# Deeper layer-norm pipeline in the first chunk: four rotating statistics banks, a rescheduled tensor and vector prologue, and a reshaped phase-1 chunk loop

A Trainium2 kernel in raw Bass, reviewed for correctness before it was run.

## The reference

~~~python
import numpy as np
import jax
import jax.numpy as jnp
def _softmax(x, axis=-1):
    return jax.nn.softmax(x, axis=axis)
def _gelu(x):
    return jax.nn.gelu(x, approximate=True)
def _silu(x):
    return jax.nn.silu(x)
def _sigmoid(x):
    return jax.nn.sigmoid(x)
def _layernorm(x, axis=-1, eps=1e-05):
    m = jnp.mean(x, axis=axis, keepdims=True)
    v = jnp.var(x, axis=axis, keepdims=True)
    return (x - m) / jnp.sqrt(v + eps)
def _scatter_add(tgt, idx, src, axis=0):
    return tgt.at[idx].add(src)
def _segment_sum(src, seg, n):
    return jax.ops.segment_sum(src, seg, n)
kernel_name = 'mk_adj_preln_d2_adj_r2_4e5a16'
def setup_inputs(seed: int=0):
    np.random.seed(seed)
    _w = jnp.asarray
    def _rec_inputs():
        import jax
        import jax.numpy as jnp
        _gk = jax.random.key(seed)
        x = -0.000929 + 1 * jax.random.normal(jax.random.fold_in(_gk, 1), (8192, 128), jnp.float32)
        _w = (1.0 + jnp.arange(8192, dtype=jnp.float32)) ** (-0.5)
        _w = _w / _w.mean()
        _pij = jnp.clip(0.000488281 * _w[:, None] * _w[None, :], 0.0, 1.0)
        _a = jax.random.uniform(jax.random.fold_in(_gk, 2), (8192, 8192)) < _pij
        _a = jnp.logical_or(_a, jnp.eye(8192, dtype=bool))
        _af = _a.astype(jnp.float32)
        _af = _af * jax.random.uniform(jax.random.fold_in(_gk, 3), (8192, 8192), jnp.float32, 0.05, 1)
        adj = _af
        return (x, adj)
    x, adj = _rec_inputs()
    def _L0_gnn_setup():
        import jax, jax.numpy as jnp
        import numpy as np
        CUTOFF = 0.5
        key = jax.random.key(seed)
        k_z, k_d, k_w, k_mu, k_sg = jax.random.split(key, 5)
        N, D_IN, D_OUT = (4096, 128, 128)
        z = jax.random.normal(k_z, (N, D_IN), dtype=jnp.float32)
        dist_matrix = jax.random.uniform(k_d, (N, N), dtype=jnp.float32)
        W = jax.random.normal(k_w, (D_IN, D_OUT), dtype=jnp.float32)
        B = jnp.zeros((D_OUT,), dtype=jnp.float32)
        mu = jax.random.normal(k_mu, (1,), dtype=jnp.float32)
        sigma = jax.random.normal(k_sg, (1,), dtype=jnp.float32)
        return {'z': z, 'dist_matrix': dist_matrix, 'W': W, 'B': B, 'mu': mu, 'sigma': sigma}
    _L0_gnn_all = _L0_gnn_setup()
    _L0_gnn_in = {k: v for k, v in _L0_gnn_all.items() if k in ('W', 'B', 'mu', 'sigma')}
    del _L0_gnn_all
    def _L1_gnn_setup():
        import jax, jax.numpy as jnp
        import numpy as np
        N = 4096
        C_IN = 128
        C_OUT = 128
        key = jax.random.key(seed)
        k1, k2, k3, k4 = jax.random.split(key, 4)
        x = jax.random.normal(k1, (N, C_IN), dtype=jnp.float32)
        adj = jax.random.uniform(k2, (N, N), dtype=jnp.float32)
        mask = jax.random.uniform(k3, (N, N), dtype=jnp.float32)
        W = jax.random.normal(k4, (C_OUT, C_IN), dtype=jnp.float32) * (1.0 / np.sqrt(C_IN))
        return {'x': x, 'adj': adj, 'mask': mask, 'W': W}
    _L1_gnn_all = _L1_gnn_setup()
    _L1_gnn_in = {k: v for k, v in _L1_gnn_all.items() if k in ('W',)}
    del _L1_gnn_all
    return {'x': x, 'adj': adj, 'L0_gnn_W': _L0_gnn_in['W'], 'L0_gnn_B': _L0_gnn_in['B'], 'L0_gnn_mu': _L0_gnn_in['mu'], 'L0_gnn_sigma': _L0_gnn_in['sigma'], 'L1_gnn_W': _L1_gnn_in['W']}
def reference(x, adj, L0_gnn_W, L0_gnn_B, L0_gnn_mu, L0_gnn_sigma, L1_gnn_W):
    import jax
    import jax.numpy as jnp
    def _L0_gnn_ref(z, dist_matrix, W, B, mu, sigma):
        import jax, jax.numpy as jnp
        import numpy as np
        CUTOFF = 0.5
        N = dist_matrix.shape[0]
        h = z @ W + B
        mask = (dist_matrix < CUTOFF) & ~jnp.eye(N, dtype=bool)
        r = jnp.where(mask, dist_matrix, 1.0)
        sens = jnp.exp(-(1.0 / r - 1.0 / mu[0]) ** 2 / (2.0 * sigma[0] ** 2))
        S = jnp.where(mask, sens, 0.0)
        return S @ h
    def _L1_gnn_ref(x, adj, mask, W):
        import jax, jax.numpy as jnp
        import numpy as np
        N = 4096
        C_IN = 128
        C_OUT = 128
        n = adj.shape[0]
        adj_eff = adj * mask + jnp.eye(n, dtype=adj.dtype)
        h = jnp.einsum('nc,oc->no', x, W)
        return jnp.matmul(adj_eff, h)
    h = jnp.maximum(_layernorm(x, axis=-1), 0.0)
    x = x + _L0_gnn_ref(h, adj, L0_gnn_W, L0_gnn_B, L0_gnn_mu, L0_gnn_sigma)
    h = jnp.maximum(_layernorm(x, axis=-1), 0.0)
    x = x + _L1_gnn_ref(h, adj, adj, L1_gnn_W)
    return x
_drawn_inputs = setup_inputs
def setup_inputs(seed=0):
    import zlib
    import numpy as np
    out = dict(_drawn_inputs(seed))
    spreads = {'L0_gnn_B': (0.0, 0.8)}
    factors = {'L0_gnn_W': 7.581}
    for name, (base, spread) in spreads.items():
        noise = np.random.default_rng([zlib.crc32(name.encode()), seed]).standard_normal(out[name].shape)
        drawn = base * np.exp(spread * noise) if base else spread * noise
        out[name] = jnp.asarray(drawn.astype(out[name].dtype))
    for name, factor in factors.items():
        out[name] = (out[name] * factor).astype(out[name].dtype)
    return out
~~~

## The kernel before

This version passed the check below.

~~~python
from contextlib import ExitStack
import concourse.bass as bass
from concourse import mybir
ALU = mybir.AluOpType
ACT = mybir.ActivationFunctionType
F32 = mybir.dt.float32
P = 128
D = 128
N = 8192
CHUNK = 512
NC = N // CHUNK
G = CHUNK // P
TILE = G * CHUNK
GROUP = 4
NG = NC // GROUP
A_RING = 4
S_RING = 8
Q_RING = 2
DIAG = CHUNK + P
LN_EPS = 1e-5
CUTOFF = 0.5
TINY = 2.0 ** -60
def order_of(s):
    with_l2, without = iter(range(GROUP * s)), iter(range(GROUP * s, NC))
    n = GROUP * s
    return [next(with_l2) if (i + 1) * n // NC > i * n // NC else next(without) for i in range(NC)]
ORDER = [order_of(s) for s in range(NG)]
L2_BASE = [sum(GROUP * GROUP * r for r in range(s)) for s in range(NG + 1)]
L2_RANK = [[sum(J < GROUP * s for J in ORDER[s][:i]) for i in range(NC + 1)] for s in range(NG)]
PH1 = NC * NC
PH2_N = [NC - GROUP * s for s in range(NG)]
PH2_BASE = [GROUP * sum(PH2_N[:s]) for s in range(NG)]
def l2_before(s, c, i):
    return L2_BASE[s] + (c - GROUP * s) * (GROUP * s) + L2_RANK[s][i]
def l2_before_back(s, c, i, back):
    if i >= back:
        return l2_before(s, c, i - back)
    if isinstance(c, int):
        return l2_before((c - 1) // GROUP, c - 1, i - back + NC) if c else 0
    return l2_before(s, c - 1, i - back + NC)
def ph2_before(s, c, k):
    return PH2_BASE[s] + (c - GROUP * s) * PH2_N[s] + k
def phase1_chunks(eng, body):
    for s in range(NG):
        if s:
            body(s, GROUP * s)
        with eng.Fori(GROUP * s + 1, GROUP * (s + 1)) as c:
            body(s, c)
def phase2_pairs(eng, body, pair0_apart=True, last_apart=False):
    for s in range(NG):
        lo, hi = GROUP * s, GROUP * (s + 1)
        if (s == 0 and pair0_apart) or (s == NG - 1 and last_apart):
            for c in range(lo, hi, 2):
                body(s, c)
        else:
            with eng.Fori(lo // 2, hi // 2) as half:
                body(s, half * 2)
def gnn_program(nc, xT, adjT, W0, B0, mu, sigma, W1T, outT):
    with ExitStack() as ctx:
        def sb(name, shape):
            return ctx.enter_context(nc.sbuf_tensor(name, shape, F32))
        def bank(name):
            return ctx.enter_context(nc.psum_tensor(name, [P, CHUNK], F32))
        def sem(name):
            return ctx.enter_context(nc.semaphore(name))
        acc_dram = nc.dram_tensor("acc_dram", [D, N], F32).ap()
        a_ring = sb("a_ring", [P, A_RING * TILE + CHUNK])
        s_ring = sb("s_ring", [P, S_RING * TILE + CHUNK])
        q_ring = sb("q_ring", [P, Q_RING * TILE])
        h1 = sb("h1", [P, NC * G, D])
        h2 = sb("h2", [P, NC * G, D])
        x_buf = [sb(f"x_buf{n}", [D, CHUNK]) for n in range(2)]
        centred_buf = [sb(f"centred_buf{n}", [D, CHUNK]) for n in range(3)]
        square_buf = [sb(f"square_buf{n}", [D, CHUNK]) for n in range(2)]
        rstd_buf = [sb(f"rstd_buf{n}", [D, CHUNK]) for n in range(2)]
        normed_buf = [sb(f"normed_buf{n}", [D, CHUNK]) for n in range(2)]
        acc_buf = square_buf[1]
        acc_in = rstd_buf
        out_buf = normed_buf
        bias_rows = sb("bias_rows", [P, D])
        w0 = sb("w0", [D, D])
        w1 = sb("w1", [D, D])
        mean_of = sb("mean_of", [D, D])
        eye_strip = sb("eye_strip", [P, (2 * GROUP - 1) * P])
        small = sb("small", [P, 16])
        mu_c, sigma_c, inv_mu, neg_2c, var2, inv_var2, neg_k, c_sq, exp_bias, tiny_c, eps_c = (
            small[:, n:n + 1] for n in range(11))
        p_l1 = bank("p_l1")
        p_l2 = [bank("p_l2a"), bank("p_l2b")]
        p_stat = [bank("p_stat0"), bank("p_stat1")]
        p_proj = [bank("p_proj0"), bank("p_proj1")]
        a_loaded = [sem(f"a_loaded{n}") for n in range(A_RING)]
        x_loaded = [sem("x_loaded0"), sem("x_loaded1")]
        weights_loaded = sem("weights_loaded")
        params_loaded = sem("params_loaded")
        param_step = sem("param_step")
        strip_zeroed = sem("strip_zeroed")
        strip_ready = sem("strip_ready")
        diag_marked = sem("diag_marked")
        premasked = sem("premasked")
        ln_done = sem("ln_done")
        recip_done = sem("recip_done")
        squared = sem("squared")
        sens_done = sem("sens_done")
        s_used = sem("s_used")
        q_ready = sem("q_ready")
        q_used = sem("q_used")
        x1_added = sem("x1_added")
        acc_added = sem("acc_added")
        acc_stored = sem("acc_stored")
        mean_done = sem("mean_done")
        centred = sem("centred")
        dev_squared = sem("dev_squared")
        var_done = sem("var_done")
        log_var_done = sem("log_var_done")
        rstd_done = sem("rstd_done")
        normed = sem("normed")
        projected = sem("projected")
        h_ready = sem("h_ready")
        sq2_ready = sem("sq2_ready")
        eye_added = sem("eye_added")
        final_done = sem("final_done")
        acc_loaded = [sem("acc_loaded0"), sem("acc_loaded1")]
        out_stored = [sem("out_stored0"), sem("out_stored1")]
        def a_tile(slot):
            return a_ring[:, slot * TILE:(slot + 1) * TILE]
        def s_tile(slot):
            return s_ring[:, slot * TILE:(slot + 1) * TILE]
        def q_tile(slot):
            return q_ring[:, slot * TILE:(slot + 1) * TILE]
        def diagonal(ring, slot):
            v = ring[:, slot * TILE:slot * TILE + G * DIAG]
            return v.rearrange("p (g n) -> p g n", g=G)[:, :, 0:P]
        def eye_if_diagonal(J, c, s):
            first = c * P + (GROUP - 1 - J) * P
            return eye_strip[:, bass.ds(first, P)].unsqueeze(1).to_broadcast([P, G, P])
        def adj_tile(c, J):
            return adjT[bass.ds(c * NC + J, 1), :, :].rearrange("t p n -> p (t n)")
        def columns(dram, c):
            return dram[:, bass.ds(c * CHUNK, CHUNK)]
        block = ctx.enter_context(nc.Block())
        @block.sync
        def _(sp):
            def load_tile(s, c, i):
                J, t = ORDER[s][i], c * NC + i
                if not (isinstance(c, int) and t < A_RING):
                    n = l2_before_back(s, c, i, A_RING - 1)
                    if not isinstance(n, int):
                        sp.compute_val(n)
                    sp.wait_ge(premasked, t - A_RING + 1)
                    if not (isinstance(n, int) and n == 0):
                        sp.wait_ge(q_ready, n)
                sp.dma_start(a_tile(i % A_RING), adj_tile(c, J)).then_inc(a_loaded[i % A_RING], 16)
            def load_x(n):
                if n >= 2:
                    sp.wait_ge(centred, n - 1)
                sp.dma_start(x_buf[n % 2][:, :], columns(xT, n)).then_inc(x_loaded[n % 2], 16)
            load_x(0)
            sp.dma_start(mu_c, mu.partition_broadcast(P)).then_inc(params_loaded, 16)
            sp.dma_start(sigma_c, sigma.partition_broadcast(P)).then_inc(params_loaded, 16)
            load_tile(0, 0, 0)
            sp.dma_start(w0[:, :], W0).then_inc(weights_loaded, 16)
            sp.dma_start(w1[:, :], W1T).then_inc(weights_loaded, 16)
            sp.dma_start(bias_rows[:, :], B0.partition_broadcast(P)).then_inc(weights_loaded, 16)
            load_x(1)
            for i in range(1, NC):
                load_tile(0, 0, i)
                if 2 <= i:
                    load_x(i)
            def chunk(s, c):
                for i in range(NC):
                    load_tile(s, c, i)
                    if i == 3:
                        sp.wait_ge(centred, c + NC - 1)
                        sp.dma_start(x_buf[0][:, :], columns(xT, c - 1)).then_inc(x_loaded[0], 16)
                    if i == 9:
                        sp.wait_ge(acc_added, c)
                        sp.dma_start(columns(acc_dram, c - 1), acc_buf[:, :]).then_inc(acc_stored, 16)
            phase1_chunks(sp, chunk)
            sp.wait_ge(centred, 2 * NC - 1)
            sp.dma_start(x_buf[0][:, :], columns(xT, NC - 1)).then_inc(x_loaded[0], 16)
            def load_tile2(s, c, k):
                n = ph2_before(s, c, k)
                if isinstance(n, int) and n < A_RING:
                    sp.wait_ge(premasked, PH1 + n - A_RING + 1)
                    sp.wait_ge(q_ready, l2_before(NG - 1, NC - 1, NC + n - A_RING + 1))
                else:
                    sp.wait_ge(sq2_ready, n - A_RING + 1)
                sp.dma_start(a_tile(k % A_RING), adj_tile(c, GROUP * s + k)).then_inc(
                    a_loaded[k % A_RING], 16)
            def pair(s, c0):
                for c in (c0, c0 + 1):
                    for k in range(PH2_N[s]):
                        load_tile2(s, c, k)
                        if isinstance(c, int) and c == 0 and k == 9:
                            sp.wait_ge(acc_added, NC)
                            sp.dma_start(columns(acc_dram, NC - 1), acc_buf[:, :]).then_inc(
                                acc_stored, 16)
            phase2_pairs(sp, pair)
        @block.tensor
        def _(pe):
            def l1(s, c, i):
                J, t = ORDER[s][i], c * NC + i
                if isinstance(c, int) and c == 0:
                    pe.wait_ge(h_ready, J + 1)
                elif i == 0:
                    pe.wait_ge(x1_added, c)
                pe.wait_ge(sens_done, t + 1)
                for g in range(G):
                    last = pe.matmul(p_l1[:, :], h1[:, J * G + g, :],
                                     s_tile(i % S_RING)[:, g * CHUNK:(g + 1) * CHUNK],
                                     start=(i == 0 and g == 0), stop=(i == NC - 1 and g == G - 1))
                last.then_inc(s_used, 1)
            def l2(s, c, i):
                J, r = ORDER[s][i], L2_RANK[s][i]
                if r == 0:
                    pe.wait_ge(acc_added, c)
                pe.wait_ge(h_ready, NC + J + 1)
                pe.wait_ge(q_ready, l2_before(s, c, i) + 1)
                for g in range(G):
                    last = pe.matmul(p_l2[0][:, :], h2[:, J * G + g, :],
                                     q_tile(r % Q_RING)[:, g * CHUNK:(g + 1) * CHUNK],
                                     start=(r == 0 and g == 0),
                                     stop=(r == GROUP * s - 1 and g == G - 1))
                last.then_inc(q_used, 1)
            def mean(n, b):
                if not (isinstance(n, int) and n < 2):
                    pe.wait_ge(rstd_done, n if b is None else n - 1)
                b = b or 0
                pe.matmul(p_stat[b][:, :], mean_of[:, :], x_buf[b][:, :], start=True,
                          stop=True).then_inc(mean_done, 1)
            def variance(n, b):
                pe.wait_ge(dev_squared, n + 1)
                pe.matmul(p_stat[b][:, :], mean_of[:, :], square_buf[b][:, :], start=True,
                          stop=True).then_inc(var_done, 1)
            def project(n, b, w, apart):
                pe.wait_ge(normed, n + 1)
                if not (isinstance(n, int) and n < 2):
                    pe.wait_ge(h_ready, n - 1 if apart else n)
                for g in range(G):
                    last = pe.matmul(p_proj[b][:, g * P:(g + 1) * P],
                                     normed_buf[b][:, g * P:(g + 1) * P], w[:, :],
                                     start=True, stop=True)
                last.then_inc(projected, 1)
            pe.wait_ge(param_step, 2)
            for m in range(NC):
                pe.wait_ge(x_loaded[m % 2], 16 * (m // 2 + 1))
                mean(m, m % 2)
                if m >= 3:
                    l1(0, 0, m - 3)
                variance(m, m % 2)
                if m == 2:
                    pe.wait_ge(weights_loaded, 48)
                if m >= 2:
                    project(m - 2, m % 2, w0, True)
            l1(0, 0, NC - 3)
            project(NC - 2, 0, w0, True)
            project(NC - 1, 1, w0, True)
            l1(0, 0, NC - 2)
            l1(0, 0, NC - 1)
            def chunk(s, c):
                for i in range(NC):
                    l1(s, c, i)
                    if i == 0:
                        mean(c + NC - 1, None)
                    if ORDER[s][i] < GROUP * s:
                        l2(s, c, i)
                    if i == 3:
                        variance(c + NC - 1, 0)
                    if i == 6:
                        project(c + NC - 1, 0, w1, False)
            phase1_chunks(pe, chunk)
            def l2_rest(s, c, par, k):
                J, n = GROUP * s + k, ph2_before(s, c, k)
                if isinstance(c, int) and c == 0:
                    pe.wait_ge(h_ready, NC + J + 1)
                if k < GROUP:
                    pe.wait_ge(eye_added, c * GROUP + k + 1)
                else:
                    pe.wait_ge(sq2_ready, n + 1)
                slot = (par * PH2_N[s] + k) % S_RING
                for g in range(G):
                    last = pe.matmul(p_l2[1 - par][:, :], h2[:, J * G + g, :],
                                     s_tile(slot)[:, g * CHUNK:(g + 1) * CHUNK],
                                     start=(k == 0 and g == 0),
                                     stop=(k == PH2_N[s] - 1 and g == G - 1))
                last.then_inc(s_used, 1)
            def pair(s, c0):
                for par in range(2):
                    c = c0 + par
                    if isinstance(c, int) and c == 1:
                        pe.wait_ge(acc_added, NC)
                    if not (isinstance(c, int) and c < 2):
                        pe.wait_ge(final_done, c - 1)
                    for k in range(PH2_N[s]):
                        if isinstance(c, int) and c == 0 and k == 0:
                            pe.wait_ge(x1_added, NC)
                            mean(2 * NC - 1, None)
                        l2_rest(s, c, par, k)
                        if isinstance(c, int) and c == 0:
                            if k == 1:
                                variance(2 * NC - 1, 0)
                            if k == 6:
                                project(2 * NC - 1, 0, w1, False)
            phase2_pairs(pe, pair)
        @block.vector
        def _(dve):
            steps = [0]
            def small_step(instruction):
                steps[0] += 1
                instruction.then_inc(param_step, 1)
                dve.wait_ge(param_step, steps[0])
            dve.memset(eye_strip[:, :], 0.0).then_inc(strip_zeroed, 1)
            small_step(dve.memset(tiny_c, TINY))
            small_step(dve.memset(mean_of[:, :], 1.0 / D))
            small_step(dve.memset(eps_c, LN_EPS))
            dve.wait_ge(params_loaded, 32)
            small_step(dve.reciprocal(inv_mu, mu_c))
            small_step(dve.tensor_scalar(neg_2c, inv_mu, -2.0, None, ALU.mult))
            small_step(dve.tensor_tensor(var2, sigma_c, sigma_c, ALU.mult))
            small_step(dve.tensor_scalar(var2, var2, 2.0, None, ALU.mult))
            small_step(dve.reciprocal(inv_var2, var2))
            small_step(dve.tensor_scalar(neg_k, inv_var2, -1.0, None, ALU.mult))
            small_step(dve.tensor_tensor(c_sq, inv_mu, inv_mu, ALU.mult))
            small_step(dve.tensor_tensor(exp_bias, c_sq, neg_k, ALU.mult))
            dve.wait_ge(strip_ready, 1)
            def premask(s, c, i):
                J, t = ORDER[s][i], c * NC + i
                dve.wait_ge(a_loaded[i % A_RING], 16 * (c * (NC // A_RING) + i // A_RING + 1))
                if GROUP * s <= J < GROUP * (s + 1):
                    d = diagonal(a_ring, i % A_RING)
                    dve.tensor_tensor(d, d, eye_if_diagonal(J, c, s), ALU.add).then_inc(diag_marked, 1)
                    dve.wait_ge(diag_marked, c * GROUP + J - GROUP * s + 1)
                if not (isinstance(c, int) and t < S_RING):
                    dve.wait_ge(s_used, t - S_RING + 1)
                dve.scalar_tensor_tensor(out=s_tile(i % S_RING), in0=a_tile(i % A_RING), scalar=CUTOFF,
                                         in1=a_tile(i % A_RING), op0=ALU.is_lt,
                                         op1=ALU.mult).then_inc(premasked, 1)
            def square(t, slot):
                dve.wait_ge(recip_done, t + 1)
                v = s_tile(slot)
                dve.scalar_tensor_tensor(out=v, in0=v, scalar=neg_2c, in1=v, op0=ALU.add,
                                         op1=ALU.mult).then_inc(squared, 1)
            def centre(n, b, cb):
                dve.wait_ge(mean_done, n + 1)
                dve.tensor_tensor(centred_buf[cb][:, :], x_buf[b][:, :], p_stat[b][:, :],
                                  ALU.subtract).then_inc(centred, 1)
            def norm_relu(n, b, cb, apart):
                dve.wait_ge(rstd_done, n + 1)
                if not (isinstance(n, int) and n < 2):
                    dve.wait_ge(projected, n - 1 if apart else n)
                dve.scalar_tensor_tensor(out=normed_buf[b][:, :], in0=centred_buf[cb][:, :], scalar=0.0,
                                         in1=rstd_buf[b][:, :], op0=ALU.max,
                                         op1=ALU.mult).then_inc(normed, 1)
            def keep_h1(n):
                dve.wait_ge(projected, n + 1)
                if n == 0:
                    dve.wait_ge(weights_loaded, 48)
                dve.tensor_tensor(h1[:, n * G:(n + 1) * G, :],
                                  p_proj[n % 2][:, :].rearrange("p (g n) -> p g n", g=G),
                                  bias_rows[:, :].unsqueeze(1).to_broadcast([P, G, D]),
                                  ALU.add).then_inc(h_ready, 1)
            def keep_h2(c):
                dve.wait_ge(projected, c + NC + 1)
                dve.tensor_copy(h2[:, bass.ds(c * G, G), :],
                                p_proj[0][:, :].rearrange("p (g n) -> p g n", g=G)).then_inc(h_ready, 1)
            def add_x1(c):
                dve.wait_ge(s_used, (c + 1) * NC)
                dve.wait_ge(x_loaded[0], 16 * (c + NC // 2 + 1))
                dve.tensor_tensor(x_buf[0][:, :], p_l1[:, :], x_buf[0][:, :],
                                  ALU.add).then_inc(x1_added, 1)
            def add_acc(s, c, l2_tiles):
                dve.wait_ge(x1_added, c + 1)
                if not (isinstance(c, int) and c == 0):
                    dve.wait_ge(acc_stored, 16 * c)
                if s == 0:
                    dve.tensor_copy(acc_buf[:, :], x_buf[0][:, :]).then_inc(acc_added, 1)
                else:
                    dve.wait_ge(q_used, l2_tiles)
                    dve.tensor_tensor(acc_buf[:, :], p_l2[0][:, :], x_buf[0][:, :],
                                      ALU.add).then_inc(acc_added, 1)
            for i in range(NC):
                premask(0, 0, i)
                centre(i, i % 2, i % 3)
                if i >= 2:
                    square(i - 2, (i - 2) % S_RING)
                    norm_relu(i - 2, i % 2, (i - 2) % 3, True)
                if i >= 3:
                    keep_h1(i - 3)
            norm_relu(NC - 2, 0, (NC - 2) % 3, True)
            keep_h1(NC - 3)
            norm_relu(NC - 1, 1, (NC - 1) % 3, True)
            keep_h1(NC - 2)
            keep_h1(NC - 1)
            def chunk(s, c):
                before = (c - 1) // GROUP if isinstance(c, int) else s
                for i in range(NC):
                    premask(s, c, i)
                    if i == 3:
                        add_x1(c - 1)
                    square(c * NC + i - 2, (i - 2) % S_RING)
                    if i == 4:
                        add_acc(before, c - 1, l2_before(s, c, 0))
                    if i == 5:
                        centre(c + NC - 1, 0, 0)
                    if i == 9:
                        norm_relu(c + NC - 1, 0, 0, False)
                    if i == 11:
                        keep_h2(c - 1)
            phase1_chunks(dve, chunk)
            square(PH1 - 2, (NC - 2) % S_RING)
            square(PH1 - 1, (NC - 1) % S_RING)
            add_x1(NC - 1)
            add_acc(NG - 1, NC - 1, L2_BASE[NG])
            centre(2 * NC - 1, 0, 0)
            norm_relu(2 * NC - 1, 0, 0, False)
            keep_h2(NC - 1)
            def finish(s, c, c0, par):
                dve.wait_ge(s_used, PH1 + ph2_before(s, c, PH2_N[s]))
                dve.wait_ge(acc_loaded[par], 8 * c0 + 16)
                if not (isinstance(c0, int) and c0 == 0):
                    dve.wait_ge(out_stored[par], 8 * c0)
                dve.tensor_tensor(out_buf[par][:, :], p_l2[1 - par][:, :], acc_in[par][:, :],
                                  ALU.add).then_inc(final_done, 1)
            def pair(s, c0):
                for par in range(2):
                    finish(s, c0 + par, c0, par)
            phase2_pairs(dve, pair)
        @block.scalar
        def _(act):
            act.preload_act_table_set("natural_log_exp_and_others")
            act.wait_ge(param_step, 3)
            def log(c, i):
                act.wait_ge(premasked, c * NC + i + 1)
                v = s_tile(i % S_RING)
                act.activation(v, v, ACT.Ln, bias=tiny_c).then_inc(ln_done, 1)
            def reciprocal(t, slot):
                act.wait_ge(ln_done, t + 1)
                v = s_tile(slot)
                act.activation(v, v, ACT.Exp, scale=-1.0).then_inc(recip_done, 1)
            def sensitivity(t, slot):
                act.wait_ge(squared, t + 1)
                v = s_tile(slot)
                act.activation(v, v, ACT.Exp, bias=exp_bias, scale=neg_k).then_inc(sens_done, 1)
            def rstd(n, b, apart):
                act.wait_ge(var_done, n + 1)
                if not (isinstance(n, int) and n < 2):
                    act.wait_ge(normed, n - 1 if apart else n)
                act.activation(rstd_buf[b][:, :], p_stat[b][:, :], ACT.Ln,
                               bias=eps_c).then_inc(log_var_done, 1)
                act.wait_ge(log_var_done, n + 1)
                act.activation(rstd_buf[b][:, :], rstd_buf[b][:, :], ACT.Exp,
                               scale=-0.5).then_inc(rstd_done, 1)
            for i in range(NC):
                log(0, i)
                if i >= 1:
                    reciprocal(i - 1, (i - 1) % S_RING)
                    rstd(i - 1, (i - 1) % 2, True)
                if i == 2:
                    act.wait_ge(param_step, 11)
                if i >= 2:
                    sensitivity(i - 2, (i - 2) % S_RING)
            rstd(NC - 1, 1, True)
            def chunk(s, c):
                for i in range(NC):
                    log(c, i)
                    reciprocal(c * NC + i - 1, (i - 1) % S_RING)
                    sensitivity(c * NC + i - 2, (i - 2) % S_RING)
                    if i == 8:
                        rstd(c + NC - 1, 0, False)
            phase1_chunks(act, chunk)
            reciprocal(PH1 - 1, (NC - 1) % S_RING)
            sensitivity(PH1 - 2, (NC - 2) % S_RING)
            sensitivity(PH1 - 1, (NC - 1) % S_RING)
            def pair(s, c0):
                for par in range(2):
                    c = c0 + par
                    for k in range(PH2_N[s]):
                        n = ph2_before(s, c, k)
                        slot = (par * PH2_N[s] + k) % S_RING
                        act.wait_ge(a_loaded[k % A_RING],
                                    16 * (PH1 // A_RING + 1 + k // A_RING)
                                    + (16 // A_RING) * (PH2_BASE[s] + (c - GROUP * s) * PH2_N[s]))
                        act.wait_ge(s_used, PH1 + n - S_RING + 1)
                        act.activation(s_tile(slot), a_tile(k % A_RING),
                                       ACT.Square).then_inc(sq2_ready, 1)
                        if isinstance(c, int) and c == 0 and k == 7:
                            rstd(2 * NC - 1, 0, False)
            phase2_pairs(act, pair)
        @block.gpsimd
        def _(pool):
            pool.wait_ge(strip_zeroed, 1)
            eye = eye_strip[:, (GROUP - 1) * P:GROUP * P]
            pool.affine_select(out=eye, in_=eye, compare_op=ALU.not_equal, fill=1.0, base=0,
                               pattern=[[-1, P]], channel_multiplier=1).then_inc(strip_ready, 1)
            def square_deviation(n, b, cb, apart):
                pool.wait_ge(centred, n + 1)
                if not (isinstance(n, int) and n < 2):
                    pool.wait_ge(var_done, n - 1 if apart else n)
                pool.tensor_tensor(square_buf[b][:, :], centred_buf[cb][:, :], centred_buf[cb][:, :],
                                   ALU.mult).then_inc(dev_squared, 1)
            for n in range(NC):
                square_deviation(n, n % 2, n % 3, True)
            def square_adj(s, c, i):
                n, r = l2_before(s, c, i), L2_RANK[s][i]
                pool.wait_ge(a_loaded[i % A_RING], 16 * (c * (NC // A_RING) + i // A_RING + 1))
                if not (isinstance(n, int) and n < Q_RING):
                    pool.wait_ge(q_used, n - Q_RING + 1)
                a = a_tile(i % A_RING)
                pool.tensor_tensor(q_tile(r % Q_RING), a, a, ALU.mult).then_inc(q_ready, 1)
            def chunk(s, c):
                for i in range(NC):
                    if i == 6:
                        square_deviation(c + NC - 1, 0, 0, False)
                    if ORDER[s][i] < GROUP * s:
                        square_adj(s, c, i)
            phase1_chunks(pool, chunk)
            def load_acc(c, par, finished):
                pool.wait_ge(acc_stored, 16 * (c + 1))
                if finished is not None:
                    pool.wait_ge(final_done, finished)
                pool.dma_start(acc_in[par][:, :], columns(acc_dram, c)).then_inc(acc_loaded[par], 16)
            def store_out(c, par):
                pool.wait_ge(final_done, c + 1)
                pool.dma_start(columns(outT, c), out_buf[par][:, :]).then_inc(out_stored[par], 16)
            def add_eye(s, c, par):
                for k in range(GROUP):
                    if isinstance(c, int) and c == 0 and k == 2:
                        square_deviation(2 * NC - 1, 0, 0, False)
                    pool.wait_ge(sq2_ready, ph2_before(s, c, k) + 1)
                    d = diagonal(s_ring, (par * PH2_N[s] + k) % S_RING)
                    pool.tensor_tensor(d, d, eye_if_diagonal(GROUP * s + k, c, s),
                                       ALU.add).then_inc(eye_added, 1)
            def pair(s, c0):
                for par in range(2):
                    c = c0 + par
                    add_eye(s, c, par)
                    if isinstance(c, int) and c == 0:
                        pool.wait_ge(normed, 2 * NC)
                        load_acc(0, 0, None)
                        load_acc(1, 1, None)
                        continue
                    store_out(c - 1, 1 - par)
                    if not (isinstance(c, int) and c == NC - 1):
                        load_acc(c + 1, 1 - par, c)
            phase2_pairs(pool, pair, last_apart=True)
            store_out(NC - 1, 1)
            for par in range(2):
                pool.wait_ge(out_stored[par], 16 * (NC // 2))
def kernel(x, adj, L0_gnn_W, L0_gnn_B, L0_gnn_mu, L0_gnn_sigma, L1_gnn_W):
    import numpy as np
    import concourse.bacc as bacc
    from concourse.bass_utils import run_bass_kernel_spmd
    tiles = np.asarray(adj).reshape(NC, CHUNK, NC, G, P).transpose(0, 2, 4, 3, 1)
    arrays = {
        "xT": np.ascontiguousarray(np.asarray(x).T),
        "adjT": np.ascontiguousarray(tiles).reshape(NC * NC, P, TILE),
        "W0": np.ascontiguousarray(L0_gnn_W),
        "B0": np.ascontiguousarray(L0_gnn_B),
        "mu": np.ascontiguousarray(L0_gnn_mu),
        "sigma": np.ascontiguousarray(L0_gnn_sigma),
        "W1T": np.ascontiguousarray(np.asarray(L1_gnn_W).T),
    }
    nc = bacc.Bacc("TRN2", target_bir_lowering=False, num_devices=1)
    args = [nc.dram_tensor(name, a.shape, mybir.dt.from_np(a.dtype), kind="ExternalInput").ap()
            for name, a in arrays.items()]
    outT = nc.dram_tensor("outT", (D, N), F32, kind="ExternalOutput").ap()
    gnn_program(nc, *args, outT)
    r = run_bass_kernel_spmd(nc, [arrays], core_ids=[0])
    return np.ascontiguousarray(r.results[0]["outT"].T)
~~~

## The change

The prologue computes the first layer norm and projection for all 16 column blocks while the first adjacency chunk streams through. The change lets the tensor engine issue each mean one block ahead of the previous variance. It rotates the statistics through four PSUM banks, one of them the phase-2 accumulator `p_l2[1]`, which is idle in phase 1. Projection, `keep_h1` and the first-layer matmuls move later by one or two steps so that the tensor engine waits less. Chunk 1 is also emitted outside the hardware loop, as the first chunk of each later group already was.

~~~diff
--- before.py
+++ after.py
@@ -41,11 +41,11 @@
 def ph2_before(s, c, k):
     return PH2_BASE[s] + (c - GROUP * s) * PH2_N[s] + k
 def phase1_chunks(eng, body):
     for s in range(NG):
-        if s:
-            body(s, GROUP * s)
-        with eng.Fori(GROUP * s + 1, GROUP * (s + 1)) as c:
+        first = max(1, GROUP * s)
+        body(s, first)
+        with eng.Fori(first + 1, GROUP * (s + 1)) as c:
             body(s, c)
 def phase2_pairs(eng, body, pair0_apart=True, last_apart=False):
     for s in range(NG):
         lo, hi = GROUP * s, GROUP * (s + 1)
@@ -86,9 +86,9 @@
         mu_c, sigma_c, inv_mu, neg_2c, var2, inv_var2, neg_k, c_sq, exp_bias, tiny_c, eps_c = (
             small[:, n:n + 1] for n in range(11))
         p_l1 = bank("p_l1")
         p_l2 = [bank("p_l2a"), bank("p_l2b")]
-        p_stat = [bank("p_stat0"), bank("p_stat1")]
+        p_stat = [bank("p_stat0"), bank("p_stat1"), bank("p_stat2"), p_l2[1]]
         p_proj = [bank("p_proj0"), bank("p_proj1")]
         a_loaded = [sem(f"a_loaded{n}") for n in range(A_RING)]
         x_loaded = [sem("x_loaded0"), sem("x_loaded1")]
         weights_loaded = sem("weights_loaded")
@@ -223,16 +223,21 @@
                                      start=(r == 0 and g == 0),
                                      stop=(r == GROUP * s - 1 and g == G - 1))
                 last.then_inc(q_used, 1)
             def mean(n, b):
-                if not (isinstance(n, int) and n < 2):
-                    pe.wait_ge(rstd_done, n if b is None else n - 1)
+                if b is None:
+                    pe.wait_ge(rstd_done, n)
+                elif n >= 4:
+                    pe.wait_ge(rstd_done, n - 3)
+                if b is not None:
+                    pe.wait_ge(x_loaded[b], 16 * (n // 2 + 1))
+                sb_ = 0 if b is None else n % 4
                 b = b or 0
-                pe.matmul(p_stat[b][:, :], mean_of[:, :], x_buf[b][:, :], start=True,
+                pe.matmul(p_stat[sb_][:, :], mean_of[:, :], x_buf[b][:, :], start=True,
                           stop=True).then_inc(mean_done, 1)
-            def variance(n, b):
+            def variance(n, b, stat):
                 pe.wait_ge(dev_squared, n + 1)
-                pe.matmul(p_stat[b][:, :], mean_of[:, :], square_buf[b][:, :], start=True,
+                pe.matmul(p_stat[stat][:, :], mean_of[:, :], square_buf[b][:, :], start=True,
                           stop=True).then_inc(var_done, 1)
             def project(n, b, w, apart):
                 pe.wait_ge(normed, n + 1)
                 if not (isinstance(n, int) and n < 2):
@@ -242,32 +247,31 @@
                                      normed_buf[b][:, g * P:(g + 1) * P], w[:, :],
                                      start=True, stop=True)
                 last.then_inc(projected, 1)
             pe.wait_ge(param_step, 2)
-            for m in range(NC):
-                pe.wait_ge(x_loaded[m % 2], 16 * (m // 2 + 1))
-                mean(m, m % 2)
+            mean(0, 0)
+            for m in range(NC + 3):
+                if m + 1 < NC:
+                    mean(m + 1, (m + 1) % 2)
+                if m >= 5:
+                    l1(0, 0, m - 5)
+                if m < NC:
+                    variance(m, m % 2, m % 4)
+                if m == 3:
+                    pe.wait_ge(weights_loaded, 48)
                 if m >= 3:
-                    l1(0, 0, m - 3)
-                variance(m, m % 2)
-                if m == 2:
-                    pe.wait_ge(weights_loaded, 48)
-                if m >= 2:
-                    project(m - 2, m % 2, w0, True)
-            l1(0, 0, NC - 3)
-            project(NC - 2, 0, w0, True)
-            project(NC - 1, 1, w0, True)
-            l1(0, 0, NC - 2)
-            l1(0, 0, NC - 1)
+                    project(m - 3, (m - 3) % 2, w0, True)
+            for i in (NC - 2, NC - 1):
+                l1(0, 0, i)
             def chunk(s, c):
                 for i in range(NC):
                     l1(s, c, i)
                     if i == 0:
                         mean(c + NC - 1, None)
                     if ORDER[s][i] < GROUP * s:
                         l2(s, c, i)
                     if i == 3:
-                        variance(c + NC - 1, 0)
+                        variance(c + NC - 1, 0, 0)
                     if i == 6:
                         project(c + NC - 1, 0, w1, False)
             phase1_chunks(pe, chunk)
             def l2_rest(s, c, par, k):
@@ -298,9 +302,9 @@
                             mean(2 * NC - 1, None)
                         l2_rest(s, c, par, k)
                         if isinstance(c, int) and c == 0:
                             if k == 1:
-                                variance(2 * NC - 1, 0)
+                                variance(2 * NC - 1, 0, 0)
                             if k == 6:
                                 project(2 * NC - 1, 0, w1, False)
             phase2_pairs(pe, pair)
         @block.vector
@@ -340,11 +344,11 @@
                 dve.wait_ge(recip_done, t + 1)
                 v = s_tile(slot)
                 dve.scalar_tensor_tensor(out=v, in0=v, scalar=neg_2c, in1=v, op0=ALU.add,
                                          op1=ALU.mult).then_inc(squared, 1)
-            def centre(n, b, cb):
+            def centre(n, b, cb, stat):
                 dve.wait_ge(mean_done, n + 1)
-                dve.tensor_tensor(centred_buf[cb][:, :], x_buf[b][:, :], p_stat[b][:, :],
+                dve.tensor_tensor(centred_buf[cb][:, :], x_buf[b][:, :], p_stat[stat][:, :],
                                   ALU.subtract).then_inc(centred, 1)
             def norm_relu(n, b, cb, apart):
                 dve.wait_ge(rstd_done, n + 1)
                 if not (isinstance(n, int) and n < 2):
@@ -380,17 +384,17 @@
                     dve.tensor_tensor(acc_buf[:, :], p_l2[0][:, :], x_buf[0][:, :],
                                       ALU.add).then_inc(acc_added, 1)
             for i in range(NC):
                 premask(0, 0, i)
-                centre(i, i % 2, i % 3)
+                centre(i, i % 2, i % 3, i % 4)
                 if i >= 2:
                     square(i - 2, (i - 2) % S_RING)
                     norm_relu(i - 2, i % 2, (i - 2) % 3, True)
-                if i >= 3:
-                    keep_h1(i - 3)
-            norm_relu(NC - 2, 0, (NC - 2) % 3, True)
-            keep_h1(NC - 3)
-            norm_relu(NC - 1, 1, (NC - 1) % 3, True)
+                if i >= 4:
+                    keep_h1(i - 4)
+            for n in (NC - 2, NC - 1):
+                norm_relu(n, n % 2, n % 3, True)
+                keep_h1(n - 2)
             keep_h1(NC - 2)
             keep_h1(NC - 1)
             def chunk(s, c):
                 before = (c - 1) // GROUP if isinstance(c, int) else s
@@ -401,9 +405,9 @@
                     square(c * NC + i - 2, (i - 2) % S_RING)
                     if i == 4:
                         add_acc(before, c - 1, l2_before(s, c, 0))
                     if i == 5:
-                        centre(c + NC - 1, 0, 0)
+                        centre(c + NC - 1, 0, 0, 0)
                     if i == 9:
                         norm_relu(c + NC - 1, 0, 0, False)
                     if i == 11:
                         keep_h2(c - 1)
@@ -411,9 +415,9 @@
             square(PH1 - 2, (NC - 2) % S_RING)
             square(PH1 - 1, (NC - 1) % S_RING)
             add_x1(NC - 1)
             add_acc(NG - 1, NC - 1, L2_BASE[NG])
-            centre(2 * NC - 1, 0, 0)
+            centre(2 * NC - 1, 0, 0, 0)
             norm_relu(2 * NC - 1, 0, 0, False)
             keep_h2(NC - 1)
             def finish(s, c, c0, par):
                 dve.wait_ge(s_used, PH1 + ph2_before(s, c, PH2_N[s]))
@@ -441,34 +445,34 @@
             def sensitivity(t, slot):
                 act.wait_ge(squared, t + 1)
                 v = s_tile(slot)
                 act.activation(v, v, ACT.Exp, bias=exp_bias, scale=neg_k).then_inc(sens_done, 1)
-            def rstd(n, b, apart):
+            def rstd(n, b, stat, apart):
                 act.wait_ge(var_done, n + 1)
                 if not (isinstance(n, int) and n < 2):
                     act.wait_ge(normed, n - 1 if apart else n)
-                act.activation(rstd_buf[b][:, :], p_stat[b][:, :], ACT.Ln,
+                act.activation(rstd_buf[b][:, :], p_stat[stat][:, :], ACT.Ln,
                                bias=eps_c).then_inc(log_var_done, 1)
                 act.wait_ge(log_var_done, n + 1)
                 act.activation(rstd_buf[b][:, :], rstd_buf[b][:, :], ACT.Exp,
                                scale=-0.5).then_inc(rstd_done, 1)
             for i in range(NC):
                 log(0, i)
                 if i >= 1:
                     reciprocal(i - 1, (i - 1) % S_RING)
-                    rstd(i - 1, (i - 1) % 2, True)
+                    rstd(i - 1, (i - 1) % 2, (i - 1) % 4, True)
                 if i == 2:
                     act.wait_ge(param_step, 11)
                 if i >= 2:
                     sensitivity(i - 2, (i - 2) % S_RING)
-            rstd(NC - 1, 1, True)
+            rstd(NC - 1, 1, 3, True)
             def chunk(s, c):
                 for i in range(NC):
                     log(c, i)
                     reciprocal(c * NC + i - 1, (i - 1) % S_RING)
                     sensitivity(c * NC + i - 2, (i - 2) % S_RING)
                     if i == 8:
-                        rstd(c + NC - 1, 0, False)
+                        rstd(c + NC - 1, 0, 0, False)
             phase1_chunks(act, chunk)
             reciprocal(PH1 - 1, (NC - 1) % S_RING)
             sensitivity(PH1 - 2, (NC - 2) % S_RING)
             sensitivity(PH1 - 1, (NC - 1) % S_RING)
@@ -484,9 +488,9 @@
                         act.wait_ge(s_used, PH1 + n - S_RING + 1)
                         act.activation(s_tile(slot), a_tile(k % A_RING),
                                        ACT.Square).then_inc(sq2_ready, 1)
                         if isinstance(c, int) and c == 0 and k == 7:
-                            rstd(2 * NC - 1, 0, False)
+                            rstd(2 * NC - 1, 0, 0, False)
             phase2_pairs(act, pair)
         @block.gpsimd
         def _(pool):
             pool.wait_ge(strip_zeroed, 1)
~~~

## The check

The check is the build for the chip, then a run in the instruction-level simulator with its race detector on. The run must end, and the outputs must be finite and agree with the reference within bounds. The ways it can end:

A. it passes
B. a data race: two accesses to the same memory (SBUF, PSUM or DRAM) that nothing orders, a PSUM bank conflict among them
C. a semaphore race: a wait that different increments can meet, or an increment or clear that is not ordered with a wait and can change what the wait sees
D. deadlock or hang: instructions wait on each other for ever, whether the build finds the cycle, the simulator stops, or the run times out
E. NaN or inf turns up in an output or on the way
F. wrong values: finite, but they differ from the reference by more than the check allows
G. a read of memory that was never written or still holds another tile's data, or an access out of bounds
H. the build refuses the kernel: no space, an operand or instruction that the hardware rules do not allow, or a check of the builder such as low-precision accumulation
I. the chip stops the program with an error

## The review, before the run

**Statistics banks.** `mean(n)` and `variance(n)` write bank `n % 4`. `centre` reads it on the vector engine and `rstd` reads it on the scalar engine.
- Reuse: `mean(n)` for n >= 4 waits `rstd_done >= n - 3`, which is the completion of `rstd(n-4)`. That follows `var_done`, `dev_squared` and `centred` of block n-4, so both old readers are finished.
- `mean(2)` and `mean(3)` need no wait, because their banks are new.
- `variance(n)` waits `dev_squared >= n+1`, which follows `centre(n)`'s read.
- All callers agree on the index: `i % 4`, `(i - 1) % 4`, the tail's 3 for block 15, and 0 everywhere after the prologue.

**Borrowed `p_l2[1]`.** Phase 1 `l2` writes only `p_l2[0]`. The last prologue reader is `rstd(15)`. `mean(16, None)` waits `rstd_done >= 16` on the tensor engine, long before `l2_rest` opens a group there with `start=True`. The two uses are ordered.

**PSUM space.** There are now `p_l1`, two `p_l2`, three `p_stat` and two `p_proj`. That is eight banks of 512 fp32, exactly 16 KiB per partition. Each tensor owns a whole bank.

**SBUF rings.**
- `x_buf`: `load_x(n)` waits `centred >= n-1`. `mean` now carries the `x_loaded` wait itself, with the same value.
- `centred_buf` (three deep): `norm_relu(i-3)` precedes `centre(i)` in vector order, and its `rstd_done` wait covers the GPSIMD reader.
- `square_buf`, `rstd_buf`, `normed_buf` and `p_proj` are two deep. Their waits `var_done`, `normed`, `projected` and `h_ready >= n-1` each name block n-2.
- `acc_buf` aliases `square_buf[1]`. `add_x1(0)` waits `s_used >= 16`, and `variance(15)` comes before `l1(0,0,15)` in tensor order.

**Counts.**
- Tensor prologue: means 0 to 15, variances 0 to 15, projections 0 to 15 (m = 3 to 18). `l1` runs 0 to 13 in the loop, then 14 and 15.
- Vector prologue: `keep_h1` 0 to 11 in the loop, 12 and 13 in the two-step tail, then 14 and 15. `norm_relu` covers 0 to 13, then 14 and 15.
- Nothing is skipped or repeated.

**Deadlock, steady state.** Tensor step m is `mean(m+1)`, `l1(m-5)`, `variance(m)`, `project(m-3)`. Vector step i is `premask(i)`, `centre(i)`, `square(i-2)`, `norm_relu(i-2)`, `keep_h1(i-4)`.
- `centre(i)` needs tensor step i-1 to open. That needs `rstd(i-4)` and block i of x, hence `centre(i-2)`.
- `norm_relu(i-2)` needs `project(i-4)` in step i-1. Before it stand `l1(i-6)`, which needs `keep_h1(i-6)` from vector step i-2, and `variance(i-1)`, which needs `centre(i-1)`.
- `rstd(i-2)` needs `variance(i-2)` and `norm_relu(i-4)`, both earlier.
- `premask(i)` needs `l1(i-8)`, in tensor step i-3.
- Every edge points backward.

**Deadlock, tail.** `norm_relu(14)` needs `project(12)` at m=15, which follows `l1(10)`. `project(14)` follows `l1(12)`, which needs `keep_h1(12)`, placed right after `norm_relu(14)`. `project(15)` follows `l1(13)`, which needs `keep_h1(13)`, placed after `norm_relu(15)`. `l1(14)` and `l1(15)` need sensitivities issued in chunk 1. Their premasks ask only for `s_used >= 9` and `>= 10`, already reached.

**Chunk 1 with integer c.** `l2_before_back(0, 1, i, 3)` is 0 on both branches, so only the empty `q_ready` wait disappears. `before` is 0. `add_acc(0, 0, 0)` drops a wait for `acc_stored >= 0`, which was trivial. `mean(16)`, `norm_relu(16)` and `project(16)` keep their waits of 16, 16 and 16/17. `Fori(2, 4)` covers chunks 2 and 3. Groups 1 to 3 are unchanged.

**Semaphores and numerics.** No semaphore gains a second incrementing engine, and waits stay monotone. The arithmetic is unchanged. Weights are waited for at m=3, just before `project(0)`.

The place that deserves the least trust is the fourth statistics bank shared with `p_l2[1]`, together with the full PSUM allocation. The `rstd_done` wait closes the ordering.

Chances: A 91%, B 3%, C 1%, D 2%, E 0.5%, F 1%, G 0.5%, H 1%, I 0%.

Forecast: A.

## The result

The version failed with a data race.

~~~text
RaceCondition: Single-core race (core 0)
WRITE(centred_buf1) without proper synchronization with prior op READ(centred_buf1) which is DVE instruction #28, but this WRITE is only synchronized with DVE instructions through #24.
Prior Instruction I-4070 : DVE TensorScalarPtr wait:S[rstd_done]>=2 out=[dt.float32@normed_buf1_set:[[512, 128], [1, 512]]] in=[dt.float32@centred_buf1_set:[[512, 128], [1, 512]], 0, dt.float32@rstd_buf1_set:[[512, 128], [1, 512]]] op0=AluOpType.max reverse0=False op1=AluOpType.mult reverse1=False apply_transpose=False is_tensor_scalar_addr=False is_scalar_tensor_tensor=True is_tensor_tensor_scan=False negate_second_output=False  update:S[normed]++1
Current Instruction I-4074 : DVE TensorTensor wait:S[mean_done]>=5 out=[dt.float32@centred_buf1_set:[[512, 128], [1, 512]]] in=[dt.float32@x_buf0_set:[[512, 128], [1, 512]], dt.float32@p_stat0_set:[[512, 128], [1, 512]]] op=AluOpType.subtract  update:S[centred]++1
~~~

## The repair

A later version passed the same check. Against the failing version:

~~~diff
--- before.py
+++ after.py
@@ -346,6 +346,8 @@
                 dve.scalar_tensor_tensor(out=v, in0=v, scalar=neg_2c, in1=v, op0=ALU.add,
                                          op1=ALU.mult).then_inc(squared, 1)
             def centre(n, b, cb, stat):
+                if isinstance(n, int) and 3 <= n < NC:
+                    dve.wait_ge(normed, n - 2)
                 dve.wait_ge(mean_done, n + 1)
                 dve.tensor_tensor(centred_buf[cb][:, :], x_buf[b][:, :], p_stat[stat][:, :],
                                   ALU.subtract).then_inc(centred, 1)
~~~

## Why

`centre(n)` writes `centred_buf[n % 3]`, which `norm_relu(n-3)` read one vector step earlier. Both are vector-engine instructions, and the checker does not accept program order as proof that the read has finished. It needs a semaphore wait that `norm_relu(n-3)` leads to. `centre` has one wait, `dve.wait_ge(mean_done, n + 1)`, so, apart from waits the vector engine itself has already passed, everything depends on what `mean(n)` comes after.

**Before the change.** Tensor step m was `mean(m)`, `variance(m)`, `project(m - 2, ...)`. So `mean(n)` stood after `project(n-3)`, which waits `pe.wait_ge(normed, n - 2)`. A met `mean_done >= n+1` therefore implied that `norm_relu(n-3)` had completed. No line stated this; the tensor order carried it.

**After the change.** Tensor step m is `mean(m + 1, ...)`, then `variance(m, ...)`, then `project(m - 3, ...)`. Now `mean(n)` follows only `project(n-5)`, which gives `normed >= n-4`. Its own wait, `pe.wait_ge(rstd_done, n - 3)`, leads to `rstd(n-4)` and reaches no later. The x load waits `centred >= n-1`, which is `centre(n-2)`, also before `norm_relu(n-3)`.

**The message, counted.** Count vector instructions from 1, without waits.
- The strip memset and eleven small steps are #1 to #12.
- Steps 0 and 1 have a diagonal add, a premask and a centre each: #13 to #18.
- Step 2 adds a square and `norm_relu(0)`: #19 to #23.
- Step 3 is the diagonal add #24, premask #25, `centre(3)` #26, square #27 and `norm_relu(1)` #28.

The current instruction waits `S[mean_done]>=5` and writes `centred_buf1`, so it is `centre(4)`. The prior one waits `S[rstd_done]>=2`, so it is `norm_relu(1)`. The latest vector instruction whose completion the vector engine had waited for is #24, through the `diag_marked` wait in `premask(0, 0, 3)`. That matches "only synchronized with DVE instructions through #24".

This also explains why block 3 was not reported. `centre(3)` overwrites what `norm_relu(0)` (#23) read, and the wait for #24 covers it. Tile 4 has J = 4, outside group 0, so it has no diagonal add and no such wait. By the same reading, blocks 5 to 15 have the same gap. The run shows only the first report.

**The repair.** `dve.wait_ge(normed, n - 2)` in `centre` waits directly for the completion of `norm_relu(n-3)`, restoring exactly the count that `project(n-3)` used to supply. It is a real wait on the reader's own completion, so it cures the missing order and does not merely silence the check. It names an instruction earlier in vector order, so it adds no cycle. At n = 3 it is redundant.

The limit `n < NC` is sound. `centre(16)` still gets its order from `mean(16, None)`, which comes after `project(15)` and its wait for `normed >= 16`.

The repair leaves the four statistics banks, the borrowed `p_l2[1]`, the moved `keep_h1` and the separate chunk 1 as they were, and the repaired version passes. None of them was the fault.

The evidence does not settle whether the unordered write ever changed a value, since the run stopped at the race.

## On a chip

Nothing shown settles whether a chip would be harmed. The VectorE skill page measures stale data between two instructions of one engine only for a read after a write, and says one intervening Vector instruction removes them; this is a write after a read, and by the code a whole `premask` stands between the two. Harm looks unlikely on that basis, but no run on a chip is shown.

## The review in hindsight

The review looked at the right pair and closed it with the wrong argument: "`norm_relu(i-3)` precedes `centre(i)` in vector order". It assumed that program order on one engine counts as completion.

The code itself argued against that. `small_step` waits on `param_step` after every instruction passed to it, `premask` waits on `diag_marked` between two vector instructions, and `rstd` waits on `log_var_done` between two scalar ones. Most of these guard a read after a write, so they do not prove the point for a write after a read, but they show that order on one engine was not being taken as completion.

The next step should have been to ask which semaphore proves that `norm_relu(n-3)` is done when `centre(n)` starts. Following `mean_done` back through the tensor loop gives `project(n-3)` in the old version and `project(n-5)` in the new one, two short of the `normed >= n-2` needed.

The review wrote down the new tensor step, "`mean(m+1)`, `l1(m-5)`, `variance(m)`, `project(m-3)`", but used it only to look for deadlock. The bank, deadlock and PSUM checks are consistent with the repaired version's pass. Its least-trusted place, the bank shared with `p_l2[1]`, was not where the fault lay.

## What to carry to other kernels

When instructions on one engine are moved earlier or later, list every wait elsewhere that relied on their old order, including buffers the change never names. For each reused buffer, name the semaphore count or the explicit drain that proves each earlier reader finished, even when reader and writer are both vector-engine instructions; this checker does not take program order between those two as proof. When a producer is hoisted ahead of a consumer's wait, recompute what its completion now implies, in numbers: here it fell from `normed >= n-2` to `normed >= n-4` against a ring of three.
